# A change to a kernel

A Trainium2 kernel in Tile for eight cores. Each change is traced through the code before it is run; then its result is given, and at the end why.

## The kernel

This version passes the check below.

~~~python
import concourse.bass as bass
import concourse.tile as tile
from concourse import mybir
from concourse.libnrt import PhysicalAddress, get_dma_mask_from_physical, logical_to_physical_core_id
from concourse.masks import make_identity
ACT = mybir.ActivationFunctionType
ALU = mybir.AluOpType
AX = mybir.AxisListType
BF = mybir.dt.bfloat16
F32 = mybir.dt.float32
I32 = mybir.dt.int32
NB, N, D, TAPS = 4, 256, 128, 17
T = NB * N
EPS = 1e-5
def input_shard_spec():
    eight = ("core_a", "core_b", "hbm")
    return {"x": (eight, None, None), "adj": (eight, None, None)}
def kernel(tc, ins, outs):
    nc = tc.nc
    I = {k.replace("L0_gnn_", ""): v for k, v in ins.items()}
    out = outs[0]
    ET = mybir.EngineType
    with (
        tc.sbuf_pool(name="sb", bufs=1) as P,
        tc.tile_pool(name="ps", bufs=1, space=bass.MemoryType.PSUM) as PS,
        nc.allow_non_contiguous_dma("bias columns"),
    ):
        y = P.tile([128, NB, 2, D], BF, name="y")
        gather = [P.tile([128, 8, 2 * D], BF, name=f"gather{b}") for b in range(NB)]
        with tc.manual_schedule(engines={ET.PE, ET.Activation, ET.DVE, ET.Pool, ET.SP}):
            compute(tc, nc, I, P, PS, y, gather, out)
def compute(tc, nc, I, P, PS, y, gather, out):
    V = nc.vector
    col = lambda a: a.rearrange("(g p) -> p g", p=128)
    cb = P.tile([128, 16], BF, name="cb")
    w2 = P.tile([128, D, TAPS], BF, name="w2")
    nc.sync.dma_start(out=w2[:, 0:64, :], in_=I["conv2_w"][:, 0:64, :])
    nc.scalar.dma_start(out=cb[:, 6:7], in_=col(I["bn1_b"]))
    xT = P.tile([128, T], BF, name="xT")
    nc.sync.dma_start_transpose(xT[:], I["x"].rearrange("b n d -> (b n) d"))
    w1T = P.tile([128, D], BF, name="w1T")
    nc.sync.dma_start_transpose(w1T[:], I["conv1_w"].rearrange("o i k -> o (i k)"))
    nc.scalar.dma_start(out=w2[:, 64:128, :], in_=I["conv2_w"][:, 64:128, :])
    ri = P.tile([128, 1], I32, name="ri")
    nc.gpsimd.iota(ri[:], [[0, 1]], base=0, channel_multiplier=1)
    wse3 = P.tile([128, 3], BF, name="wse3")
    nc.gpsimd.dma_start(out=cb[:, 0:1], in_=col(I["bn1_v"]))
    nc.gpsimd.dma_start(out=wse3[:], in_=I["w_se"].rearrange("c d -> d c"))
    nc.gpsimd.dma_start(out=cb[:, 2:3], in_=col(I["bn1_g"]))
    nc.gpsimd.dma_start(out=cb[:, 4:5], in_=col(I["bn1_m"]))
    ident = P.tile([128, 128], BF, name="ident")
    make_identity(nc, ident[:])
    nc.scalar.dma_start(out=cb[:, 1:2], in_=col(I["bn2_v"]))
    nc.scalar.dma_start(out=cb[:, 3:4], in_=col(I["bn2_g"]))
    bmsg = P.tile([128, D], BF, name="bmsg")
    nc.scalar.dma_start(out=bmsg[:], in_=I["b_msg"].rearrange("(r d) -> r d", r=1).broadcast_to([128, D]))
    wmT = P.tile([128, D], BF, name="wmT")
    nc.sync.dma_start_transpose(wmT[:], I["w_msg"][:, :])
    adjT = P.tile([128, 2, NB * N], BF, name="adjT")
    nc.sync.dma_start_transpose(adjT[:], I["adj"].rearrange("b n m -> (b n) m"))
    whT = P.tile([128, 3 * D], BF, name="whT")
    nc.sync.dma_start_transpose(whT[:], I["w_hh"][:, :])
    wiT = P.tile([128, 2, 3 * D], BF, name="wiT")
    nc.sync.dma_start_transpose(wiT[:], I["w_ih"][:, :])
    warm = P.tile([128, 512], BF, name="warm")
    V.memset(warm[:], -1.0)
    mhalf = P.tile([128, 2], F32, name="mhalf")
    nc.gpsimd.memset(mhalf[:], -0.5)
    leps = P.tile([128, 1], F32, name="leps")
    nc.gpsimd.memset(leps[:], (EPS / D) ** 0.5)
    wa = P.tile([1, 1], F32, name="wa")
    nc.scalar.activation(wa[:], warm[0:1, 0:1], ACT.Exp)
    wp = PS.tile([128, 512], F32, name="wp", tag="c", bufs=2)
    def spin(n, cols=512):
        for _ in range(n):
            nc.tensor.matmul(wp[:, 0:cols], warm[:, 0:128], warm[:, 0:cols], start=True, stop=True)
    spin(6)
    rm = P.tile([128, 1], I32, name="rm")
    V.tensor_single_scalar(rm[:], ri[:], 31, op=ALU.bitwise_and)
    rf = P.tile([128, 1], F32, name="rf")
    V.tensor_copy(rf[:], rm[:])
    K = P.tile([128, 16], F32, name="K")
    kc = lambda i: K[:, i : i + 1]
    isS, g2, g5, g8, g11, neg, loN, cN, t1, cM, oneM, isS2 = [kc(i) for i in range(12)]
    V.tensor_single_scalar(isS, rf[:], 2.5, op=ALU.is_lt)
    V.tensor_single_scalar(g2, rf[:], 2.5, op=ALU.is_gt)
    V.tensor_single_scalar(g5, rf[:], 5.5, op=ALU.is_gt)
    V.tensor_single_scalar(g8, rf[:], 8.5, op=ALU.is_gt)
    V.tensor_single_scalar(g11, rf[:], 11.5, op=ALU.is_gt)
    V.tensor_scalar(neg, isS, 1.0, None, op0=ALU.subtract)
    V.tensor_sub(loN, g5, g8)
    V.tensor_sub(oneM, g2, g8)
    V.tensor_scalar(isS2, isS, 2.0, None, op0=ALU.mult)
    V.scalar_tensor_tensor(t1, g5, -1.0, loN, op0=ALU.mult, op1=ALU.subtract)
    V.tensor_scalar(cN, t1, 1.0, None, op0=ALU.add)
    V.scalar_tensor_tensor(t1, g11, -2.0, g8, op0=ALU.mult, op1=ALU.add)
    V.tensor_add(cM, t1, isS2)
    b1 = P.tile([128, 1], F32, name="b1")
    wS = P.tile([128, 11, 3], BF, name="wS")
    V.tensor_copy(wS[:], wse3[:].unsqueeze(1).broadcast_to([128, 11, 3]))
    wSf = wS[:].rearrange("p a c -> p (a c)")
    sp = PS.tile([128, N], F32, name="sp", tag="g", bufs=4)
    for b in range(NB):
        nc.tensor.matmul(sp[32 * b : 32 * b + 32, :], wSf[:, 0:32], xT[:, b * N : (b + 1) * N], start=True, stop=True)
    ve = P.tile([128, 2], F32, name="ve")
    rs = P.tile([128, 2], F32, name="rs")
    sc = P.tile([128, 2], F32, name="sc")
    bb = P.tile([128, 2], F32, name="bb")
    def bn_scale(i):
        k = slice(i, i + 1)
        nc.gpsimd.tensor_scalar(ve[:, k], cb[:, k], EPS, None, op0=ALU.add)
        nc.gpsimd.tensor_tensor(rs[:, k], ve[:, k], mhalf[:, k], op=ALU.pow)
        nc.gpsimd.tensor_mul(sc[:, k], cb[:, 2 + i : 3 + i], rs[:, k])
    bn_scale(0)
    nc.gpsimd.tensor_mul(b1[:], cb[:, 4:5], sc[:, 0:1])
    nc.gpsimd.tensor_sub(b1[:], cb[:, 6:7], b1[:])
    nc.gpsimd.dma_start(out=cb[:, 5:6], in_=col(I["bn2_m"]))
    nc.gpsimd.dma_start(out=cb[:, 7:8], in_=col(I["bn2_b"]))
    cen = P.tile([128, 128], BF, name="cen")
    V.tensor_scalar(cen[:], ident[:], -1.0 / D, None, op0=ALU.add)
    cen2 = P.tile([128, 128], BF, name="cen2")
    V.tensor_scalar(cen2[:], cen[:], 2.0, None, op0=ALU.mult)
    cenm = P.tile([128, 128], BF, name="cenm")
    V.tensor_scalar(cenm[:], cen[:], -1.0, None, op0=ALU.mult)
    h = P.tile([128, NB, 2, N // 2], BF, name="h")
    hp = []
    for i in range(2):
        p = PS.tile([128, 512], F32, name="p1", tag="g", bufs=4)
        nc.tensor.matmul(p[:], w1T[:], xT[:, i * 512 : (i + 1) * 512], start=True, stop=True)
        hp.append(p)
    def conv1_out(i):
        nc.scalar.activation(h[:, 2 * i : 2 * i + 2].rearrange("p b c j -> p b j c"), hp[i][:].rearrange("p (b j c) -> p b j c", b=2, c=2), ACT.Relu, bias=b1[:], scale=sc[:, 0:1])
    conv1_out(0)
    conv1_out(1)
    sb = P.tile([128, N], BF, name="sbf")
    V.tensor_copy(sb[:], sp[:])
    u = P.tile([128, N], BF, name="u")
    V.tensor_scalar(u[:], sb[:], neg, isS, op0=ALU.mult, op1=ALU.add)
    pq = P.tile([128, N], F32, name="pq")
    V.tensor_mul(pq[:], u[:], sb[:])
    fh = P.tile([128, N], BF, name="fh")
    tn = P.tile([128, N], F32, name="tn")
    tm = P.tile([128, N], F32, name="tm")
    bn_scale(1)
    nc.gpsimd.tensor_scalar(tm[:], pq[:], g11, oneM, op0=ALU.mult, op1=ALU.add)
    nc.gpsimd.tensor_mul(bb[:, 1:2], cb[:, 5:6], sc[:, 1:2])
    nc.gpsimd.tensor_sub(bb[:, 1:2], cb[:, 7:8], bb[:, 1:2])
    nc.gpsimd.dma_start(out=cb[:, 8:11], in_=col(I["b_ih"]))
    nc.gpsimd.dma_start(out=cb[:, 11:14], in_=col(I["b_hh"]))
    gb = P.tile([128, 4], F32, name="gb")
    def gate_bias():
        nc.gpsimd.tensor_add(gb[:, 0:2], cb[:, 8:10], cb[:, 11:13])
        nc.gpsimd.tensor_scalar(gb[:, 1:2], gb[:, 1:2], -1.0, None, op0=ALU.mult)
        nc.gpsimd.tensor_copy(gb[:, 2:3], cb[:, 10:11])
        nc.gpsimd.tensor_copy(gb[:, 3:4], cb[:, 13:14])
    fn = P.tile([128, N], BF, name="fn")
    fm = P.tile([128, N], BF, name="fm")
    spin(1, 256)
    w2T = P.tile([128, TAPS, D], BF, name="w2T")
    wP = P.tile([128, 9, D], BF, name="wP")
    wQ = P.tile([128, 9, D], BF, name="wQ")
    hs = P.tile([128, NB, N // 2], BF, name="hs")
    taps = list(range(0, TAPS, 2)) + list(range(1, TAPS, 2))
    for g, (k0, kn) in enumerate(((0, 5), (5, 4), (9, 4), (13, 4))):
        p = PS.tile([128, 5, D], BF, name="pw", **(dict(tag="t", bufs=2) if g < 2 else dict(tag="g", bufs=4)))
        for k in range(k0, k0 + kn):
            nc.tensor.transpose(p[:, k - k0, :], w2[:, :, taps[k]], ident[:])
        if g < 2:
            V.tensor_copy(w2T[:, k0 : k0 + kn, :], p[:, 0:kn, :])
            if g == 0:
                V.tensor_add(hs[:, 0:2], h[:, 0:2, 0, :], h[:, 0:2, 1, :])
                V.tensor_copy(fh[:], pq[:])
        else:
            nc.scalar.copy(w2T[:, k0 : k0 + kn, :], p[:, 0:kn, :])
    V.tensor_scalar(tn[:], pq[:], loN, g8, op0=ALU.mult, op1=ALU.add)
    V.scalar_tensor_tensor(fm[:], fh[:], cM, tm[:], op0=ALU.mult, op1=ALU.add)
    V.scalar_tensor_tensor(fn[:], fh[:], cN, tn[:], op0=ALU.mult, op1=ALU.add)
    V.tensor_sub(wP[:, 0:4, :], w2T[:, 9:13, :], w2T[:, 0:4, :])
    V.tensor_sub(wP[:, 4:8, :], w2T[:, 13:17, :], w2T[:, 4:8, :])
    V.tensor_scalar(wP[:, 8, :], w2T[:, 8, :], -1.0, None, op0=ALU.mult)
    V.tensor_sub(wQ[:, 1:9, :], w2T[:, 9:17, :], w2T[:, 1:9, :])
    V.tensor_scalar(wQ[:, 0, :], w2T[:, 0, :], -1.0, None, op0=ALU.mult)
    xc = P.tile([128, T], BF, name="xc")
    conv_p = {}
    H = N // 2
    def conv2(b0, nb, part):
        bs = slice(b0, b0 + nb)
        if part == "T":
            conv_p[b0] = (PS.tile([128, nb, H], F32, name="pT", tag="c", bufs=2), PS.tile([128, 2, nb, H], F32, name="pPQ", tag="c", bufs=2))
        pT, pPQ = conv_p[b0]
        if part == "T":
            dst, w, src = pT[:], w2T, hs[:, bs, :]
        else:
            c = "PQ".index(part)
            dst, w, src = pPQ[:, c], (wP, wQ)[c], h[:, bs, 1 - c, :]
        for m in range(-4, 5):
            lo, hi = max(0, -m), min(H, H - m)
            nc.tensor.matmul(dst[:, :, lo:hi], w[:, m + 4, :], src[:, :, lo + m : hi + m], start=(part != "Q" and m == -4), stop=(m == 4), skip_group_check=True)
    tx = {}
    def conv_t(b0, nb):
        t = P.tile([128, nb, H], F32, name="tsb", bufs=2)
        nc.scalar.activation(t[:], conv_p[b0][0][:], ACT.Identity, bias=bb[:, 1:2], scale=sc[:, 1:2])
        tx[b0] = P.tile([128, 2, nb, H], F32, name="tx", bufs=2)
        xv = xT[:, b0 * N : (b0 + nb) * N].rearrange("p (b j c) -> p c b j", b=nb, c=2)
        nc.gpsimd.tensor_add(tx[b0][:], xv, t[:].unsqueeze(1).broadcast_to([128, 2, nb, H]))
    def conv_out(b0, nb):
        a = P.tile([128, 2, nb, H], F32, name="ca", bufs=2)
        V.scalar_tensor_tensor(a[:], conv_p[b0][1][:], sc[:, 1:2], tx[b0][:], op0=ALU.mult, op1=ALU.add)
        nc.scalar.activation(
            xc[:, b0 * N : (b0 + nb) * N].rearrange("p (b j c) -> p c b j", b=nb, c=2), a[:], ACT.Relu
        )
    msg = P.tile([128, 8, D], BF, name="msg")
    def messages():
        for i in range(2):
            p = PS.tile([128, 4, D], F32, name="pm", tag="t", bufs=2)
            nc.tensor.matmul(p[:], ident[:], bmsg[:].unsqueeze(1).broadcast_to([128, 4, D]), start=True, stop=False, skip_group_check=True)
            for c in range(4):
                k = 4 * i + c
                nc.tensor.matmul(p[:, c, :], xT[:, k * 128 : (k + 1) * 128], wmT[:], start=False, stop=True, skip_group_check=True)
            if i == 0:
                nc.scalar.activation(msg[:, 0:4, :], p[:], ACT.Relu)
            else:
                V.tensor_relu(msg[:, 4:8, :], p[:])
    xn = P.tile([128, T], BF, name="xn")
    am = P.tile([128, NB, 2, N], BF, name="am")
    def dist():
        ps = []
        for b in range(NB):
            p = PS.tile([128, 2, N], F32, name="pd", tag="g", bufs=4)
            ps.append(p)
        for mc in range(2):
            for b in range(NB):
                nc.tensor.matmul(
                    ps[b][:, mc, :],
                    fm[32 * b : 32 * b + 15, mc * 128 : (mc + 1) * 128],
                    fn[32 * b : 32 * b + 15, :],
                    start=True, stop=True,
                )
        for b in range(NB):
            e = P.tile([128, 2, N], BF, name="e", bufs=4)
            nc.scalar.activation(e[:], ps[b][:], ACT.Exp)
            V.tensor_mul(am[:, b], e[:], adjT[:, :, b * N : (b + 1) * N])
    def nmp(h):
        q = PS.tile([128, 2, N], F32, name="pn", tag="t", bufs=2)
        for i in range(2):
            b = 2 * h + i
            for mc in range(2):
                nc.tensor.matmul(q[:, i, :], msg[:, 2 * b + mc, :], am[:, b, mc, :], start=(i == 0 and mc == 0), stop=(mc == 1), skip_group_check=True)
        V.tensor_copy(xn[:, h * 512 : (h + 1) * 512], q[:].rearrange("p a n -> p (a n)"))
    G = lambda g: slice(g * D, (g + 1) * D)
    def mm(p, w, r, start, stop):
        nc.tensor.matmul(p, w, r, start=start, stop=stop, skip_group_check=True)
    class Piece:
        def __init__(self, b, c=None):
            self.b, self.c = b, c
            self.n = N if c is None else N // 2
            self.ts = slice(b * N, (b + 1) * N) if c is None else slice(b * N + c, (b + 1) * N, 2)
    def gru_pre(o):
        o.A = PS.tile([128, 2, o.n], F32, name="pA", tag="g", bufs=4)
        o.B = PS.tile([128, 2, o.n], F32, name="pB", tag="g", bufs=4)
        r, hn, gn, z = o.A[:, 0, :], o.A[:, 1, :], o.B[:, 0, :], o.B[:, 1, :]
        mm(r, whT[:, G(0)], xT[:, o.ts], True, False)
        mm(hn, whT[:, G(2)], xT[:, o.ts], False, True)
        mm(z, whT[:, G(1)], xT[:, o.ts], True, False)
        mm(r, wiT[:, 1, G(0)], xn[:, o.ts], False, False)
        mm(gn, wiT[:, 1, G(2)], xn[:, o.ts], False, False)
        mm(z, wiT[:, 1, G(1)], xn[:, o.ts], False, False)
    def gru_post(*os):
        for o in os:
            mm(o.A[:, 0, :], wiT[:, 0, G(0)], xc[:, o.ts], False, True)
        for o in os:
            mm(o.B[:, 1, :], wiT[:, 0, G(1)], xc[:, o.ts], False, True)
            mm(o.B[:, 0, :], wiT[:, 0, G(2)], xc[:, o.ts], False, True)
    def gate(*os):
        for o in os:
            o.r = P.tile([128, o.n], BF, name="r", bufs=2)
            nc.scalar.activation(o.r[:], o.A[:, 0, :], ACT.Sigmoid, bias=gb[:, 0:1])
        for o in os:
            o.z = P.tile([128, o.n], BF, name="omz", bufs=2)
            nc.scalar.activation(o.z[:], o.B[:, 1, :], ACT.Sigmoid, bias=gb[:, 1:2], scale=-1.0)
        for o in os:
            o.v = P.tile([128, o.n], F32, name="v", bufs=2)
            V.scalar_tensor_tensor(o.v[:], o.A[:, 1, :], gb[:, 3:4], o.r[:], op0=ALU.add, op1=ALU.mult)
        for o in os:
            V.tensor_add(o.v[:], o.B[:, 0, :], o.v[:])
    def cand(o):
        o.m = P.tile([128, o.n], BF, name="n", bufs=2)
        nc.scalar.activation(o.m[:], o.v[:], ACT.Tanh, bias=gb[:, 2:3])
    def early(o):
        o.w = P.tile([128, o.n], BF, name="w", bufs=2)
        V.tensor_mul(o.w[:], o.z[:], xT[:, o.ts])
    def late(o):
        o.t = P.tile([128, o.n], BF, name="tt", bufs=2)
        V.tensor_mul(o.t[:], o.z[:], o.m[:])
    def blend(o):
        d = P.tile([128, o.n], BF, name="d", bufs=2)
        V.tensor_sub(d[:], o.m[:], xT[:, o.ts])
        o.t = P.tile([128, o.n], BF, name="tt", bufs=2)
        V.tensor_mul(o.t[:], o.z[:], d[:])
    def ln_x(o):
        o.cs = range(2) if o.c is None else [o.c]
        o.q = PS.tile([128, len(o.cs), D], F32, name="py", tag="c" if o.b == 3 else "t", bufs=2)
        for i, c in enumerate(o.cs):
            nc.tensor.matmul(o.q[:, i, :], xT[:, o.b * N + c : (o.b + 1) * N : 2], cen2[:], start=(i == 0), stop=False, skip_group_check=True)
    def ln_w(o):
        nk = len(o.cs)
        for i in range(nk):
            nc.tensor.matmul(o.q[:, i, :], o.w[:, i::nk], cenm[:], start=False, stop=False, skip_group_check=True)
    def ln_t(o):
        nk = len(o.cs)
        for i in range(nk):
            nc.tensor.matmul(o.q[:, i, :], o.t[:, i::nk], cen[:], start=False, stop=True, skip_group_check=True)
    def ln_stat(o):
        nk = len(o.cs)
        ss = P.tile([128, nk], F32, name="ss", bufs=2)
        for i in range(nk):
            j = P.tile([128, D], BF, name="junk", bufs=2)
            nc.scalar.activation(j[:], o.q[:, i, :], ACT.Square, bias=leps[:], scale=D**-0.5, accum_out=ss[:, i : i + 1])
        o.g = P.tile([128, nk], F32, name="gl", bufs=2)
        nc.gpsimd.tensor_tensor(o.g[:], ss[:], mhalf[:, 0:nk], op=ALU.pow)
    def ln_out(o):
        if o.c is None:
            V.tensor_mul(y[:, o.b], o.q[:], o.g[:].unsqueeze(2).broadcast_to([128, 2, D]))
        else:
            V.tensor_scalar(y[:, o.b, o.c, :], o.q[:, 0, :], o.g[:], None, op0=ALU.mult)
    conv2(0, 2, "T")
    conv_t(0, 2)
    messages()
    dist()
    conv2(0, 2, "P")
    V.tensor_add(hs[:, 2:4], h[:, 2:4, 0, :], h[:, 2:4, 1, :])
    conv2(0, 2, "Q")
    gate_bias()
    nc.scalar.activation(wa[:], warm[0:1, 0:1], ACT.Sigmoid)
    conv_out(0, 2)
    nmp(0)
    nmp(1)
    with tc.collective(replica_groups=[list(range(8))], shared_outs=[g[:] for g in gather], sems=NB) as cc:
        out_v = out.rearrange("(r b) (p c) d -> b p r (c d)", r=8, c=2)
        def send(b, parts, sem):
            y_v = y[:, b].rearrange("p c d -> p (c d)")
            for arm in tc.SwitchCoreId([mybir.EngineType.Pool, mybir.EngineType.SP]):
                rank = arm.logical % 8
                phys = lambda r: logical_to_physical_core_id(arm.logical - rank + r, arm.node_id_4, trn_type="TRN2")
                masks = [get_dma_mask_from_physical(phys(r), phys(0)) for r in range(1, 8)]
                if rank:
                    root = PhysicalAddress.from_phys(phys(0), node_id=arm.node_id_4)
                    for i in range(parts):
                        cols = slice(i * 2 * D // parts, (i + 1) * 2 * D // parts)
                        cc.remote_dma(gather[b][:, rank, cols], y_v[:, cols], remote_sem=cc.sems[sem + i], pid=root.pnc, routing_id=root.rid, dma_engine_mask=masks[rank - 1])
                else:
                    if b == 0:
                        cc.wait_entry_barrier(synchronizes=[g[:] for g in gather])
                    inc = sum(bin(m).count("1") for m in masks)
                    nc.sync.dma_start(out=out_v[b, :, 0], in_=y_v)
                    for i in range(parts):
                        cc.wait_inc(cc.sems[sem + i], inc, acquire=[gather[b][:]])
                    nc.sync.dma_start(out=out_v[b, :, 1:8], in_=gather[b][:, 1:8, :])
        o0, o1, o2, o3 = (Piece(b) for b in range(NB))
        gru_pre(o0)
        gru_pre(o1)
        gru_post(o0, o1)
        gate(o0, o1)
        ln_x(o0)
        ln_x(o1)
        conv2(2, 1, "T")
        conv_t(2, 1)
        conv2(2, 1, "P")
        conv2(2, 1, "Q")
        cand(o0)
        cand(o1)
        blend(o0)
        conv_out(2, 1)
        blend(o1)
        gru_pre(o2)
        ln_t(o0)
        conv2(3, 1, "T")
        ln_stat(o0)
        gru_post(o2)
        gate(o2)
        conv_t(3, 1)
        ln_t(o1)
        ln_stat(o1)
        conv2(3, 1, "P")
        conv2(3, 1, "Q")
        ln_out(o0)
        send(0, 1, 0)
        cand(o2)
        conv_out(3, 1)
        blend(o2)
        ln_out(o1)
        send(1, 1, 1)
        gru_pre(o3)
        ln_x(o2)
        ln_x(o3)
        gru_post(o3)
        ln_t(o2)
        gate(o3)
        ln_stat(o2)
        early(o3)
        ln_w(o3)
        cand(o3)
        late(o3)
        ln_out(o2)
        send(2, 1, 2)
        ln_t(o3)
        ln_stat(o3)
        ln_out(o3)
        send(3, 1, 3)
~~~

## The check

Each version is built for the chip and then run in the instruction-level simulator with its race detector on. The run must end, and the outputs must be finite and agree with the reference within bounds. A version can fail by a data race, a semaphore race, a deadlock, NaN or inf, wrong values, a read of memory that it has not written, or a refusal by the build. The simulator fills memory that was never written with NaN and refuses most reads of bytes that still belong to an earlier tile. Tile gives a tile its slot at its first write; tiles of one tag take their slots in the order in which the code first writes them, while other ready work may be reordered; a deadlock over slots is found when the kernel is built.

## Change 1, to the kernel above

~~~diff
--- before.py
+++ after.py
@@ -33,23 +33,24 @@
     V = nc.vector
     col = lambda a: a.rearrange("(g p) -> p g", p=128)
     cb = P.tile([128, 16], BF, name="cb")
-    w2 = P.tile([128, D, TAPS], BF, name="w2")
-    nc.sync.dma_start(out=w2[:, 0:64, :], in_=I["conv2_w"][:, 0:64, :])
-    nc.scalar.dma_start(out=cb[:, 6:7], in_=col(I["bn1_b"]))
     xT = P.tile([128, T], BF, name="xT")
     nc.sync.dma_start_transpose(xT[:], I["x"].rearrange("b n d -> (b n) d"))
-    w1T = P.tile([128, D], BF, name="w1T")
-    nc.sync.dma_start_transpose(w1T[:], I["conv1_w"].rearrange("o i k -> o (i k)"))
-    nc.scalar.dma_start(out=w2[:, 64:128, :], in_=I["conv2_w"][:, 64:128, :])
+    wse3 = P.tile([128, 3], BF, name="wse3")
+    nc.scalar.dma_start(out=wse3[:], in_=I["w_se"].rearrange("c d -> d c"))
+    w2 = P.tile([128, D, TAPS], BF, name="w2")
+    for i in range(2):
+        nc.scalar.dma_start(out=w2[64 * i : 64 * i + 64], in_=I["conv2_w"][64 * i : 64 * i + 64])
+    w1 = P.tile([128, D], BF, name="w1")
+    nc.sync.dma_start(out=w1[:], in_=I["conv1_w"].rearrange("o i k -> o (i k)"))
+    nc.sync.dma_start(out=cb[:, 6:7], in_=col(I["bn1_b"]))
     ri = P.tile([128, 1], I32, name="ri")
     nc.gpsimd.iota(ri[:], [[0, 1]], base=0, channel_multiplier=1)
-    wse3 = P.tile([128, 3], BF, name="wse3")
     nc.gpsimd.dma_start(out=cb[:, 0:1], in_=col(I["bn1_v"]))
-    nc.gpsimd.dma_start(out=wse3[:], in_=I["w_se"].rearrange("c d -> d c"))
     nc.gpsimd.dma_start(out=cb[:, 2:3], in_=col(I["bn1_g"]))
     nc.gpsimd.dma_start(out=cb[:, 4:5], in_=col(I["bn1_m"]))
     ident = P.tile([128, 128], BF, name="ident")
     make_identity(nc, ident[:])
+    nc.gpsimd.dma_start(out=cb[:, 5:6], in_=col(I["bn2_m"]))
     nc.scalar.dma_start(out=cb[:, 1:2], in_=col(I["bn2_v"]))
     nc.scalar.dma_start(out=cb[:, 3:4], in_=col(I["bn2_g"]))
     bmsg = P.tile([128, D], BF, name="bmsg")
@@ -96,6 +97,10 @@
     V.scalar_tensor_tensor(t1, g11, -2.0, g8, op0=ALU.mult, op1=ALU.add)
     V.tensor_add(cM, t1, isS2)
     b1 = P.tile([128, 1], F32, name="b1")
+    p = PS.tile([128, D], BF, name="pw1", tag="c", bufs=2)
+    nc.tensor.transpose(p[:], w1[:], ident[:])
+    w1T = P.tile([128, D], BF, name="w1T")
+    V.tensor_copy(w1T[:], p[:])
     wS = P.tile([128, 11, 3], BF, name="wS")
     V.tensor_copy(wS[:], wse3[:].unsqueeze(1).broadcast_to([128, 11, 3]))
     wSf = wS[:].rearrange("p a c -> p (a c)")
@@ -114,7 +119,6 @@
     bn_scale(0)
     nc.gpsimd.tensor_mul(b1[:], cb[:, 4:5], sc[:, 0:1])
     nc.gpsimd.tensor_sub(b1[:], cb[:, 6:7], b1[:])
-    nc.gpsimd.dma_start(out=cb[:, 5:6], in_=col(I["bn2_m"]))
     nc.gpsimd.dma_start(out=cb[:, 7:8], in_=col(I["bn2_b"]))
     cen = P.tile([128, 128], BF, name="cen")
     V.tensor_scalar(cen[:], ident[:], -1.0 / D, None, op0=ALU.add)
@@ -130,23 +134,12 @@
         hp.append(p)
     def conv1_out(i):
         nc.scalar.activation(h[:, 2 * i : 2 * i + 2].rearrange("p b c j -> p b j c"), hp[i][:].rearrange("p (b j c) -> p b j c", b=2, c=2), ACT.Relu, bias=b1[:], scale=sc[:, 0:1])
-    conv1_out(0)
-    conv1_out(1)
     sb = P.tile([128, N], BF, name="sbf")
-    V.tensor_copy(sb[:], sp[:])
     u = P.tile([128, N], BF, name="u")
-    V.tensor_scalar(u[:], sb[:], neg, isS, op0=ALU.mult, op1=ALU.add)
     pq = P.tile([128, N], F32, name="pq")
-    V.tensor_mul(pq[:], u[:], sb[:])
     fh = P.tile([128, N], BF, name="fh")
     tn = P.tile([128, N], F32, name="tn")
     tm = P.tile([128, N], F32, name="tm")
-    bn_scale(1)
-    nc.gpsimd.tensor_scalar(tm[:], pq[:], g11, oneM, op0=ALU.mult, op1=ALU.add)
-    nc.gpsimd.tensor_mul(bb[:, 1:2], cb[:, 5:6], sc[:, 1:2])
-    nc.gpsimd.tensor_sub(bb[:, 1:2], cb[:, 7:8], bb[:, 1:2])
-    nc.gpsimd.dma_start(out=cb[:, 8:11], in_=col(I["b_ih"]))
-    nc.gpsimd.dma_start(out=cb[:, 11:14], in_=col(I["b_hh"]))
     gb = P.tile([128, 4], F32, name="gb")
     def gate_bias():
         nc.gpsimd.tensor_add(gb[:, 0:2], cb[:, 8:10], cb[:, 11:13])
@@ -155,23 +148,37 @@
         nc.gpsimd.tensor_copy(gb[:, 3:4], cb[:, 13:14])
     fn = P.tile([128, N], BF, name="fn")
     fm = P.tile([128, N], BF, name="fm")
-    spin(1, 256)
     w2T = P.tile([128, TAPS, D], BF, name="w2T")
     wP = P.tile([128, 9, D], BF, name="wP")
     wQ = P.tile([128, 9, D], BF, name="wQ")
     hs = P.tile([128, NB, N // 2], BF, name="hs")
-    taps = list(range(0, TAPS, 2)) + list(range(1, TAPS, 2))
-    for g, (k0, kn) in enumerate(((0, 5), (5, 4), (9, 4), (13, 4))):
-        p = PS.tile([128, 5, D], BF, name="pw", **(dict(tag="t", bufs=2) if g < 2 else dict(tag="g", bufs=4)))
-        for k in range(k0, k0 + kn):
-            nc.tensor.transpose(p[:, k - k0, :], w2[:, :, taps[k]], ident[:])
-        if g < 2:
-            V.tensor_copy(w2T[:, k0 : k0 + kn, :], p[:, 0:kn, :])
-            if g == 0:
-                V.tensor_add(hs[:, 0:2], h[:, 0:2, 0, :], h[:, 0:2, 1, :])
-                V.tensor_copy(fh[:], pq[:])
+    V.tensor_copy(sb[:], sp[:])
+    V.tensor_scalar(u[:], sb[:], neg, isS, op0=ALU.mult, op1=ALU.add)
+    for o in range(2):
+        oc = slice(64 * o, 64 * o + 64)
+        pe = PS.tile([128, 9, 64], BF, name="pwe", tag="t", bufs=2)
+        for k in range(9):
+            nc.tensor.transpose(pe[:, k, :], w2[oc, :, 2 * k], ident[oc, oc])
+        V.tensor_copy(w2T[:, 0:9, oc], pe[:])
+        if o == 0:
+            V.tensor_mul(pq[:], u[:], sb[:])
+        po = PS.tile([128, 8, 64], BF, name="pwo", tag="g", bufs=4)
+        for k in range(8):
+            nc.tensor.transpose(po[:, k, :], w2[oc, :, 2 * k + 1], ident[oc, oc])
+        if o == 0:
+            nc.scalar.copy(w2T[:, 9:17, oc], po[:])
+            conv1_out(0)
         else:
-            nc.scalar.copy(w2T[:, k0 : k0 + kn, :], p[:, 0:kn, :])
+            conv1_out(1)
+            nc.scalar.copy(w2T[:, 9:17, oc], po[:])
+    bn_scale(1)
+    nc.gpsimd.tensor_scalar(tm[:], pq[:], g11, oneM, op0=ALU.mult, op1=ALU.add)
+    nc.gpsimd.tensor_mul(bb[:, 1:2], cb[:, 5:6], sc[:, 1:2])
+    nc.gpsimd.tensor_sub(bb[:, 1:2], cb[:, 7:8], bb[:, 1:2])
+    nc.gpsimd.dma_start(out=cb[:, 8:11], in_=col(I["b_ih"]))
+    nc.gpsimd.dma_start(out=cb[:, 11:14], in_=col(I["b_hh"]))
+    V.tensor_add(hs[:, 0:2], h[:, 0:2, 0, :], h[:, 0:2, 1, :])
+    V.tensor_copy(fh[:], pq[:])
     V.tensor_scalar(tn[:], pq[:], loN, g8, op0=ALU.mult, op1=ALU.add)
     V.scalar_tensor_tensor(fm[:], fh[:], cM, tm[:], op0=ALU.mult, op1=ALU.add)
     V.scalar_tensor_tensor(fn[:], fh[:], cN, tn[:], op0=ALU.mult, op1=ALU.add)
~~~

### Trace

**Step 1. The hunks in order.**
- Loads: `w2` moves to two ACT-queue DMAs split on partitions 0:64 and 64:128. `wse3` moves from Pool to ACT. The `w1T` DMA transpose becomes a plain load of a new `w1` [128,128] BF on SP. `cb[:, 6:7]` moves to SP, and `cb[:, 5:6]` goes earlier on Pool (its old place is a later hunk).
- PE transpose: new PSUM tile `pw1` (tag "c", 256 B per partition), then `w1T` by VectorE copy.
- Removed block: the two `conv1_out` calls, `sb`, `u`, `pq`, `bn_scale(1)`, `tm`, `bb`, two bias DMAs and `spin(1, 256)`. All but the spin reappear later.
- Tap loop: four `pw` tiles become `pwe` [128,9,64] (tag "t") and `pwo` [128,8,64] (tag "g") for two output-channel halves. `hs[:, 0:2]` and `fh` move after the loop.

**Step 2. Loads.** Does `w2` still cover everything? Trip 0 writes `w2[0:64]` and trip 1 writes `w2[64:128]`, each from the same rows of `conv2_w`, [64,128,17] on both sides. All 128 partitions get 4352 bytes. The first transpose half reads only partitions 0:64; Tile orders reads after these DMAs.

`wse3` loads "c d -> d c" as 128 by 3 two-byte runs, under `allow_non_contiguous_dma`. That is 384 short runs over 16 engines, far below 65,535 each. The Trainium skill's DMA page says a casting DMA must be issued from GpSimd, so would the move away from Pool meet a cast? The dtype of `w_se` is not printed. Its fellow inputs `bn1_b`, `b_msg` and `conv2_w` already load into BF tiles from ACT and SP, and `x`, `w_msg` go through a two-byte transpose, which points to BF inputs throughout. A small residual doubt remains here.

All DMA transposes remain on SP, one stream. One is removed, none moved to another queue.

**Step 3. `w1T`.** `w1[:]` holds [o, i]. The transpose gives p[i, o], BF in and BF out, 128 even elements in one bank. `V.tensor_copy(w1T[:], p[:])` yields the layout which the DMA transpose gave. `ident` comes from `make_identity` on Pool, whose queue needs nothing from PE before it. The consumer `nc.tensor.matmul(p[:], w1T[:], ...)` stands later in the text than the copy. The name `p` is rebound, but `hp.append(p)` takes the later tiles.

**Step 4. Tag "c", two slots.** First writes in order: `wp` by `spin(6)` takes slot 0, `pw1` slot 1, then `pT` and `pPQ` of `conv2(0, 2)` need both. Is `wp` still used after `pw1`? The only other call, `spin(1, 256)`, is deleted, so `wp` ends with spin(6), on PE ahead of `pw1`. `pw1` ends at the `w1T` copy, which precedes `sb` on VectorE. Both slots are free before `conv2` is reached, since `conv2` on PE follows the `p1` matmuls, which already need that copy. No cycle arises.

**Step 5. Tag "g", four slots.** `sp` takes 0, the two `p1` tiles 1 and 2, `pwo` of o=0 takes 3, and `pwo` of o=1 must reuse one. Which frees without needing PE past that point? `V.tensor_copy(sb[:], sp[:])` now stands before the loop, needs only the `sp` matmuls, and on VectorE only earlier ready work precedes it. Slot 0 frees.

ACT runs `copy po0`, `conv1_out(0)`, `conv1_out(1)`, `copy po1`. The first needs PE's o=0 odd taps, the next two need `p1`, `b1` and `sc[:, 0:1]`, and the last needs PE's o=1 odd taps. PE does not wait on `conv1_out` before those transposes. Afterwards the four `pd` tiles of `dist` need all four slots; their releases are these four ACT instructions, all before `conv_t` in the ACT queue.

**Step 6. Tag "t", two slots.** `pwe` o=0 and o=1 take slots 0 and 1, and each is copied by VectorE. Then `pm` reuses both in `messages`. VectorE order is `sb`, `u`, copy pe0, `pq`, copy pe1, `hs`, `fh`, `tn`, `fm`. `hs` waits on ACT's `conv1_out(0)`, already shown free of PE loops. `fm` waits on `tm` from Pool, which waits on `pq`, earlier on VectorE. `bn_scale(1)` ahead of `tm` needs only `cb` loads and `mhalf`. Every edge points to earlier text.

**Step 7. Transpose legality and indices.** For o=1, k=0: the input is `w2[64:128, :, 0]`, K=64, 128 columns; the identity is `ident[64:128, 64:128]`, a true 64 by 64 identity starting on the same partition. The output `pe[:, 0, :]` is [128,64]. Both operands start at partition 64, a legal row position. The last trip k=8 reads tap 16; odd k=7 reads tap 15, within 17.

`w2T[:, 0:9, oc]` holds even taps and `w2T[:, 9:17, oc]` odd taps, as the old `taps` list ordered them. Both halves of `oc` are written before `wP` and `wQ` read them.

The sizes are 9·64·2 = 1152 B and 8·64·2 = 1024 B, each within one 2 KiB bank. Each slice starts at k·128 B, a multiple of 4, with 64 elements, so the paired two-byte writes that the Trainium skill's PSUM page describes land at their own addresses.

**Step 8. Row tiles into one bank.** Rows 0:64 and 64:128 are different row tiles, and the PSUM page warns that two of these writing one bank and quadrant at once collide. Do they share a bank? `pe` and `po` are allocated inside the loop: o=0 writes t0 and g3, o=1 writes t1 and g0. g0's earlier writer, the `sp` matmul, is followed by a VectorE read that releases the slot. Reuse by `pm` and `pd` follows VectorE or ACT reads in the same way. The bank separation closes the question.

**Step 9. Moved reads and removed waits.** `cb[:, 5:6]` is loaded before `bb` reads it; `cb[:, 6:7]` is loaded before `b1`. `cb[:, 8:14]` is loaded before `gate_bias()`, which is called after `conv2(0, 2, "Q")`. `pq` is written before `tm`, `fh` and `tn` read it. `hs[:, 2:4]` reads `h` after both `conv1_out` calls. The deleted spin guarded no data. SBUF grows by 256 B for `w1`.

**Step 10. Weighing.** No fault was found. The riskiest new access is the transposes from partitions 64:128, whose bank sharing is closed by `pe = PS.tile(...)` and `po = PS.tile(...)` inside the `o` loop. The slot reuse by the second `pwo` is closed by the early `V.tensor_copy(sb[:], sp[:])`. The forecast is a pass, with the unseen dtype of `w_se` as the small remainder.

Verdict before the run: it passes the check (chance of passing: 90 in 100).

### Result

The version passed the check.

## Why change 1 passed

A near version read memory that it had not written, or went out of bounds:

~~~text
concourse.bass_interp.WorkerFailure: Worker process crashed during simulation: 1 (exit code 1), 2 (exit code 1), 3 (exit code 1), 4 (exit code 1), 5 (exit code 1), 6 (exit code 1), 7 (exit code 1), 8 (exit code 1)
Worker 1 raised RuntimeError: Attempt to read data for sbuf tensor pq_209 (id: 43) accessed memory that's uninitialized
(The other workers' errors are in this exception's `raised`, and on stderr.)
~~~

From that version to this one:

~~~diff
--- before.py
+++ after.py
@@ -141,10 +141,4 @@
     tn = P.tile([128, N], F32, name="tn")
     tm = P.tile([128, N], F32, name="tm")
-    bn_scale(1)
-    nc.gpsimd.tensor_scalar(tm[:], pq[:], g11, oneM, op0=ALU.mult, op1=ALU.add)
-    nc.gpsimd.tensor_mul(bb[:, 1:2], cb[:, 5:6], sc[:, 1:2])
-    nc.gpsimd.tensor_sub(bb[:, 1:2], cb[:, 7:8], bb[:, 1:2])
-    nc.gpsimd.dma_start(out=cb[:, 8:11], in_=col(I["b_ih"]))
-    nc.gpsimd.dma_start(out=cb[:, 11:14], in_=col(I["b_hh"]))
     gb = P.tile([128, 4], F32, name="gb")
     def gate_bias():
@@ -178,4 +172,10 @@
             conv1_out(1)
             nc.scalar.copy(w2T[:, 9:17, oc], po[:])
+    bn_scale(1)
+    nc.gpsimd.tensor_scalar(tm[:], pq[:], g11, oneM, op0=ALU.mult, op1=ALU.add)
+    nc.gpsimd.tensor_mul(bb[:, 1:2], cb[:, 5:6], sc[:, 1:2])
+    nc.gpsimd.tensor_sub(bb[:, 1:2], cb[:, 7:8], bb[:, 1:2])
+    nc.gpsimd.dma_start(out=cb[:, 8:11], in_=col(I["b_ih"]))
+    nc.gpsimd.dma_start(out=cb[:, 11:14], in_=col(I["b_hh"]))
     V.tensor_add(hs[:, 0:2], h[:, 0:2, 0, :], h[:, 0:2, 1, :])
     V.tensor_copy(fh[:], pq[:])
~~~

The easiest place to break is the first reader of `pq`. The change moves its only writer, `V.tensor_mul(pq[:], u[:], sb[:])`, from before the tap loop into it, under `if o == 0:`. Pool's `nc.gpsimd.tensor_scalar(tm[:], pq[:], g11, oneM, ...)` reads it.

In the near version that Pool line still stood next to the `tm` tile, above the loop, so in the code's order the read came before any write. Tile builds its dependencies from the accesses traced so far, so no later write can feed an earlier read. The simulator reported `sbuf tensor pq_209` as uninitialized. The differing lines are the block of six that begins with `bn_scale(1)`; of these only the `tm` line reads `pq`, so the message fits that line alone.

The passing version puts the block after the loop, so `tm`, then `fh` and `tn`, all follow the write in the text. The rule comes from the message and the check's statement on unwritten memory.

The other risk is the fifth "g" tile, the second `pwo`. `V.tensor_copy(sb[:], sp[:])` stands before the loop and is the only reader of `sp`, so that slot can free. Transposes from partitions 0:64 and 64:128 write separate `pwe` and `pwo` tiles.

On a chip. No chip run of this version is shown, and a pass in the simulator leaves that open.

The trace in hindsight. The forecast was right. Step 9 decided it: "`pq` is written before `tm`, `fh` and `tn` read it", backed by the VectorE order in step 6. Step 9 gave the point one clause and did not name it as the riskiest, though the near version fails there.

Step 7's "as the old `taps` list ordered them" holds: the list gave even taps in places 0 to 8 and odd taps in 9 to 16. The counts hold: 1152 B, 1024 B, 384 runs, tap 15 at odd k=7.

Step 2 rested on a guess about the dtype of `w_se`; the accepted build makes a refused cast there unlikely. The pass also shows that the build met no deadlock over the slots of steps 4 to 6; it does not show which slot each tile took.

To carry over. When a tile's only writer is moved later, into a loop, list every reader on every engine and check that each now stands after the write in the code, Pool readers included.
